# A change to a kernel

A Trainium2 kernel in raw Bass. Each change is traced through the code before it is run; then its result is given, and at the end why.

## The kernel

This version passes the check below. Parts that the changes do not touch are left out, as marked.

~~~python
from contextlib import ExitStack
import concourse.bass as bass
from concourse import mybir
# ... lines 4 to 9 stand in the diff
HALF = 512
CHUNK = 32
LN_EPS, RMS_EPS = 1e-5, 1e-6
# ... lines 13 to 25 stand in the diff
    F = (wpack.shape[2] - 1) // (2 + 1 / P)
    F = int(round(F))
    FT = F // P
    NT = N // P
    NCH = N // CHUNK
    TOP = 2
# ... lines 32 to 38 stand in the diff
    DH = D // H
    with ExitStack() as ctx:
        def sb(name, shape, dt=F32):
            return ctx.enter_context(nc.sbuf_tensor(name, shape, dt))
        def sem(name):
            return ctx.enter_context(nc.semaphore(name))
        hid_ps = ctx.enter_context(nc.psum_tensor("hid_ps", [P, 2, N], F32))
        y_ps = ctx.enter_context(nc.psum_tensor("y_ps", [P, N], F32))
        aux_ps = ctx.enter_context(nc.psum_tensor("aux_ps", [P, N], F32))
# ... lines 48 to 54 stand in the diff
        conv_w, conv_b = vec_sb[:, 0:4], vec_sb[:, 4:5]
        dt_bias, norm_scale, mix_col = vec_sb[:, 5:6], vec_sb[:, 6:7], vec_sb[:, 7:7 + H]
        rope_sb = sb("rope_sb", [P, 2, N])
        head_eye = sb("head_eye", [P, DH])
        mix_sb = sb("mix_sb", [P, H, DH])
        in_chunk = sb("in_chunk", [P, N])
        cum_cap = sb("cum_cap", [P, NCH])
        w_sb = sb("w_sb", [P, 2, TOP, PACK])
        f_stat = sb("f_stat", [P, NT, 6])
        f_mv = sb("f_mv", [P, NT, 2])
# ... lines 65 to 71 stand in the diff
        top_v = sb("top_v", [P, 8])
        top_i = sb("top_i", [P, 8], U32)
        top_d = sb("top_d", [P, 1])
        top_t = sb("top_t", [P, 1])
        coef = sb("coef", [P, 2, TOP])
        bias2a = sb("bias2a", [P, 1])
        bias2 = sb("bias2", [P, 2, 1])
        hid = sb("hid", [P, HBUF, N])
# ... lines 80 to 90 stand in the diff
        xs = sb("xs", [P, PAD + N])
        xc = sb("xc", [P, N])
        xc_tanh = sb("xc_tanh", [P, N])
        silu = sb("silu", [P, N])
        dt_e = sb("dt_e", [P, N])
        dt_raw = sb("dt_raw", [P, N])
        dt_t = sb("dt_t", [P, N])
        decay = sb("decay", [P, N])
        dstep = sb("dstep", [P, N])
        alpha = sb("alpha", [P, N])
        small = sb("small", [P, 2, NCH])
        small_e = sb("small_e", [P, 2, NCH])
        cumd = sb("cumd", [P, NCH])
        ncd = sb("ncd", [P, NCH])
        carry = sb("carry", [P, NCH])
        carry_p = sb("carry_p", [P, NCH])
        va = sb("va", [P, N])
        vb = sb("vb", [P, N])
        vr = sb("vr", [P, N])
        u = sb("u", [P, N])
        local = sb("local", [P, N])
        final = sb("final", [P, N])
        gate_t = sb("gate_t", [P, N])
        gated = sb("gated", [P, N])
        def first_of(t):
            return t[:, :].rearrange("p (c t) -> p c t", t=CHUNK)[:, :, 0]
# ... lines 117 to 124 stand in the diff
        f_stats_step, f_aggr_done = sem("f_stats_step"), sem("f_aggr_done")
        f_var_eps, f_rstd_done, f_norm_done = sem("f_var_eps"), sem("f_rstd_done"), sem("f_norm_done")
        f_turned, zt_ready, zsum_ready, zwide_ready = (
            sem("f_turned"), sem("zt_ready"), sem("zsum_ready"), sem("zwide_ready"))
# ... lines 129 to 134 stand in the diff
        m_stats_step, m_aggr_done, m_pool_step = sem("m_stats_step"), sem("m_aggr_done"), sem("m_pool_step")
        m_h_done, m_norm_done, x_plus_h = sem("m_h_done"), sem("m_norm_done"), sem("x_plus_h")
        m_turned, xs_ready, xs_clipped, conv_step = (
            sem("m_turned"), sem("xs_ready"), sem("xs_clipped"), sem("conv_step"))
        silu_tanh, silu_done = sem("silu_tanh"), sem("silu_done")
        dt_up, dt_exp, dt_ln, dt_done = sem("dt_up"), sem("dt_exp"), sem("dt_ln"), sem("dt_done")
        decay_sum, decay_done, dstep_done, first_done = (
            sem("decay_sum"), sem("decay_done"), sem("dstep_done"), sem("first_done"))
        cumd_done, ncd_done, small_done = sem("cumd_done"), sem("ncd_done"), sem("small_done")
        alpha_exp, small_exp, alpha_done = sem("alpha_exp"), sem("small_exp"), sem("alpha_done")
        v_up, v_cos, vs_up, v_sin, v_rot, u_ready = (
            sem("v_up"), sem("v_cos"), sem("vs_up"), sem("v_sin"), sem("v_rot"), sem("u_ready"))
        local_done, carry_done, carry_scaled, u_seeded, final_done = (
# ... lines 148 to 162 stand in the diff
            def load_x(b):
                sp.dma_start(xt[:, b, :, :], x[b].rearrange("(t p) d -> p t d", p=P)).then_inc(x_in[b], 16)
            def load_experts(q):
                if q >= 2:
# ... lines 167 to 190 stand in the diff
        def _(pool):
            pool.dma_start(proj_sb[:, :, :], proj.rearrange("p (k n) -> p k n", n=P)).then_inc(proj_in, 16)
            pool.dma_start(rope_sb[:, :, :], rope.rearrange("k p n -> p k n")).then_inc(rope_in, 16)
            nc.gpsimd.memset(ident[:, :], 0.0).then_inc(made_ident, 1)
# ... lines 195 to 201 stand in the diff
            nc.gpsimd.memset(small[:, 1, 0:1], 0.0).then_inc(made_const, 1)
            nc.gpsimd.memset(cum_cap[:, :], CUM_DECAY_MAX).then_inc(made_const, 1)
            def pass_rstd(q):
                pool.wait_ge(f_aggr_done, NT * (q + 1))
                if q:
# ... lines 207 to 236 stand in the diff
                nc.gpsimd.tensor_tensor(xb, xb, m_h[:, :, :], ALU.add).then_inc(x_plus_h, 1)
            def mixer_input(b):
                pool.wait_ge(v_cos, b + 1)
                pool.wait_ge(v_sin, b + 1)
                if b:
                    pool.wait_ge(final_done, b)
                nc.gpsimd.tensor_tensor(vr[:, :], va[:, :], vb[:, :], ALU.add).then_inc(v_rot, 1)
                pool.wait_ge(v_rot, b + 1)
                pool.wait_ge(dt_done, b + 1)
                nc.gpsimd.tensor_tensor(u[:, :], vr[:, :], dt_t[:, :], ALU.mult).then_inc(u_ready, 1)
            pool.wait_ge(made_const, 2)
            pass_rstd(0)
            nc.gpsimd.memset(in_chunk[:, :], 1.0).then_inc(made_const, 1)
# ... lines 250 to 265 stand in the diff
            def turn_z(q):
                act.wait_ge(f_turned, q + 1)
                if q >= 2:
# ... lines 269 to 286 stand in the diff
                                     bias=bias).then_inc(hid_ready, 1)
            def pass_out(q):
                act.wait_ge(hid_used, SLOTS * (q + 1))
                act.wait_ge(bias2_ready, q + 1)
                if q:
                    act.wait_ge(y_turned, q)
                nc.scalar.activation(yt[:, :], y_ps[:, :], ACT.Identity,
                                     bias=bias2[:, q % 2, :]).then_inc(yt_ready, 1)
            def mixer_scale(b):
                act.wait_ge(m_turned, b + 1)
                if b:
                    act.wait_ge(conv_step, 4 * b)
                nc.scalar.activation(xs[:, PAD:], aux_ps[:, :], ACT.Copy, scale=norm_scale).then_inc(xs_ready, 1)
            def mixer_silu(b):
# ... lines 301 to 304 left out
            def mixer_dt(b):
# ... lines 306 to 308 left out
                nc.scalar.preload_act_table_set("natural_log_exp_and_others")
                nc.scalar.activation(dt_e[:, :], aux_ps[:, :], ACT.Exp, bias=dt_bias).then_inc(dt_exp, 1)
                act.wait_ge(dt_exp, b + 1)
                nc.scalar.activation(dt_raw[:, :], dt_e[:, :], ACT.Ln, bias=1.0).then_inc(dt_ln, 1)
            def mixer_decay(b):
                act.wait_ge(dstep_done, b + 1)
                if b:
                    act.wait_ge(final_done, b)
                nc.scalar.preload_act_table_set("natural_log_exp_and_others")
                nc.scalar.activation(alpha[:, :], dstep[:, :], ACT.Exp).then_inc(alpha_exp, 1)
                act.wait_ge(small_done, b + 1)
                nc.scalar.activation(small_e[:, :, :], small[:, :, :], ACT.Exp).then_inc(small_exp, 1)
            def mixer_gate(b):
                act.wait_ge(gate_up, b + 1)
# ... lines 323 to 369 stand in the diff
                    pe.wait_ge(w2_scaled, TOP * (q + 1))
                    if q:
                        pe.wait_ge(yt_ready, q)
                w2 = w_sb[:, q % 2, k, W2_AT + f * P:W2_AT + (f + 1) * P]
                for h in range(2):
                    cols = slice(h * HALF, (h + 1) * HALF)
                    last = nc.tensor.matmul(y_ps[:, cols], w2, hid[:, slot % HBUF, cols],
                                            start=t == 0, stop=t == SLOTS - 1)
                last.then_inc(hid_used, 1)
            reader = []
            def take_aux(*next_reader):
                if reader:
                    pe.wait_ge(*reader.pop())
                reader.append(next_reader)
            def turn(tiles):
                for t in range(NT):
                    last = nc.tensor.transpose(aux_ps[:, t * P:(t + 1) * P], tiles(t), ident[:, :])
                return last
            def project(w, src):
                for h in range(2):
                    cols = slice(h * HALF, (h + 1) * HALF)
                    last = nc.tensor.matmul(aux_ps[:, cols], w, src[:, cols], start=True, stop=True)
# ... lines 392 to 398 stand in the diff
                take_aux(logits_read, q + 1)
                nc.tensor.matmul(aux_ps[:, 0:E], zsum_wide[:, :], gate_sb[:, :],
                                 start=True, stop=True).then_inc(logits_up, 1)
            def post(q):
                pe.wait_ge(yt_ready, q + 1)
                take_aux(x_updated, q + 1)
                turn(lambda t: yt[:, t * P:(t + 1) * P]).then_inc(y_turned, 1)
            def mixer_norm(b):
                pe.wait_ge(m_norm_done, NT * (b + 1))
                take_aux(xs_ready, b + 1)
# ... lines 409 to 414 stand in the diff
                take_aux(v_cos, b + 1)
                project(proj_sb[:, 1, :], silu).then_inc(v_up, 1)
            def mixer_vs(b):
                take_aux(v_sin, b + 1)
                project(proj_sb[:, 2, :], silu).then_inc(vs_up, 1)
            def mixer_gate(b):
                take_aux(gate_tanh, b + 1)
# ... lines 422 to 427 stand in the diff
                pe.wait_ge(gated_done, b + 1)
                take_aux(x_mixed, b + 1)
                for t in range(NT):
                    cols = slice(t * P, (t + 1) * P)
                    last = nc.tensor.matmul(aux_ps[:, cols], gated[:, cols], proj_sb[:, 4, :],
                                            start=True, stop=True)
# ... lines 434 to 467 stand in the diff
            V = nc.vector
            def pass_stats(q):
                b = q % B
                if q < B:
                    dve.wait_ge(x_in[b], 16)
                else:
                    dve.wait_ge(x_mixed, b + 1)
# ... lines 475 to 480 stand in the diff
                    V.bn_aggr(f_mv[:, t, :], f_stat[:, t, :]).then_inc(f_aggr_done, 1)
            def pass_normalise(q):
                dve.wait_ge(f_rstd_done, q + 1)
                if q:
                    dve.wait_ge(f_turned, q)
                dve.wait_ge(f_aggr_done, NT * (q + 1))
# ... lines 487 to 497 stand in the diff
                dve.wait_ge(logits_read, q + 1)
# ... lines 499 to 505 stand in the diff
                V.tensor_tensor(top_d[:, :], top_v[:, 0:1], top_v[:, 1:2], ALU.subtract).then_inc(diff_ready, 1)
            def coefficients(q):
                dve.wait_ge(tanh_ready, q + 1)
                for k in range(TOP):
# ... lines 510 to 516 stand in the diff
                dve.wait_ge(bias2a_ready, q + 1)
                V.scalar_tensor_tensor(bias2[:, q % 2, :], b2[1], coef[:, q % 2, 1:2], bias2a[:, :],
                                       ALU.mult, ALU.add).then_inc(bias2_ready, 1)
            def update_x(q):
                dve.wait_ge(y_turned, q + 1)
                xb = xt[:, q % B, :, :].rearrange("p t d -> p (t d)")
                V.tensor_tensor(xb, aux_ps[:, :], xb, ALU.add).then_inc(x_updated, 1)
            def mixer_stats(b):
                dve.wait_ge(x_updated, b + 1)
# ... lines 526 to 550 stand in the diff
                dve.wait_ge(xs_clipped, b + 1)
                V.tensor_scalar(xc[:, :], xs[:, 0:N], conv_w[:, 0:1], conv_b, ALU.mult, ALU.add).then_inc(conv_step, 1)
                for k in range(1, 4):
                    dve.wait_ge(conv_step, 4 * b + k)
                    V.scalar_tensor_tensor(xc[:, :], xs[:, k:k + N], conv_w[:, k:k + 1], xc[:, :],
                                           ALU.mult, ALU.add).then_inc(conv_step, 1)
            def mixer_silu(b):
                dve.wait_ge(silu_tanh, b + 1)
                if b:
                    dve.wait_ge(gate_up, b)
                V.scalar_tensor_tensor(silu[:, :], xc_tanh[:, :], 1.0, xc[:, :],
                                       ALU.add, ALU.mult).then_inc(silu_done, 1)
            def mixer_decay(b):
# ... lines 564 to 568 left out
                V.tensor_tensor_scan(decay[:, :], in_chunk[:, :], dt_t[:, :], 0.0,
                                     ALU.mult, ALU.add).then_inc(decay_sum, 1)
# ... lines 571 to 575 left out
                V.tensor_tensor(dstep[:, 1:N], decay[:, 0:N - 1], decay[:, 1:N], ALU.subtract).then_inc(dstep_done, 1)
                if b:
                    dve.wait_ge(small_exp, b)
                V.tensor_scalar(small[:, 0, :], first_of(decay), -1.0, None, ALU.mult).then_inc(first_done, 1)
                V.tensor_tensor_scan(cumd[:, :], last_of(decay), cum_cap[:, :], 0.0,
                                     ALU.add, ALU.min).then_inc(cumd_done, 1)
                dve.wait_ge(cumd_done, b + 1)
                V.tensor_scalar(ncd[:, :], cumd[:, :], cumd[:, 0:1], DECAY_MAX,
                                ALU.subtract, ALU.min).then_inc(ncd_done, 1)
                dve.wait_ge(ncd_done, b + 1)
                V.tensor_tensor(small[:, 1, 1:NCH], ncd[:, 0:NCH - 1], ncd[:, 1:NCH],
                                ALU.subtract).then_inc(small_done, 1)
            def mixer_cos(b):
# ... lines 589 to 591 left out
                V.tensor_tensor(va[:, :], aux_ps[:, :], rope_sb[:, 0, :], ALU.mult).then_inc(v_cos, 1)
            def mixer_sin(b):
                dve.wait_ge(vs_up, b + 1)
                V.tensor_tensor(vb[:, :], aux_ps[:, :], rope_sb[:, 1, :], ALU.mult).then_inc(v_sin, 1)
            def mixer_scan(b):
# ... lines 597 to 600 left out
                V.tensor_tensor_scan(local[:, :], alpha[:, :], u[:, :], 0.0, ALU.mult, ALU.add).then_inc(local_done, 1)
                dve.wait_ge(local_done, b + 1)
                dve.wait_ge(small_exp, b + 1)
                V.tensor_tensor_scan(carry[:, 1:NCH], last_of(local)[:, 0:NCH - 1], small_e[:, 1, 1:NCH], 0.0,
                                     ALU.add, ALU.mult).then_inc(carry_done, 1)
                dve.wait_ge(carry_done, b + 1)
                V.tensor_tensor(carry_p[:, 1:NCH], carry[:, 1:NCH], small_e[:, 0, 1:NCH],
                                ALU.mult).then_inc(carry_scaled, 1)
                dve.wait_ge(carry_scaled, b + 1)
                V.tensor_tensor(first_of(u)[:, 1:NCH], first_of(u)[:, 1:NCH], carry_p[:, 1:NCH],
                                ALU.add).then_inc(u_seeded, 1)
# ... lines 612 to 614 left out
                V.tensor_tensor_scan(final[:, :], alpha[:, :], u[:, :], 0.0, ALU.mult, ALU.add).then_inc(final_done, 1)
            def mixer_gated(b):
                dve.wait_ge(gate_tanh, b + 1)
                dve.wait_ge(heads_up, b + 1)
                if b:
                    dve.wait_ge(out_up, b)
                V.scalar_tensor_tensor(gated[:, :], gate_t[:, :], 1.0, aux_ps[:, :],
                                       ALU.add, ALU.mult).then_inc(gated_done, 1)
            def mixer_add(b):
                dve.wait_ge(out_up, b + 1)
                dve.wait_ge(x_plus_h, b + 1)
                xb = xt[:, b, :, :].rearrange("p t d -> p (t d)")
                V.tensor_tensor(xb, aux_ps[:, :], xb, ALU.add).then_inc(x_mixed, 1)
            pass_stats(0)
            pass_normalise(0)
            dve.wait_ge(made_const, 2)
# ... lines 631 to 641 stand in the diff
            for m in range(H):
                V.tensor_scalar(mix_sb[:, m, :], head_eye[:, :], mix_col[:, m:m + 1], None,
                                ALU.mult).then_inc(made_mix, 1)
# ... lines 645 to 683 stand in the diff
    import numpy as np
    import concourse.bacc as bacc
    from concourse.bass_utils import run_bass_kernel_spmd
    def arr(a):
        return np.ascontiguousarray(np.asarray(a))
    x = arr(L0_attn_x)
    B, N, D = x.shape
    H = L0_attn_head_mix.shape[0]
    dh = D // H
    E, _, F = L0_ffn_w1.shape
    ft = F // D
# ... lines 695 to 701 stand in the diff
    vecs = np.concatenate([arr(L0_attn_conv_w).reshape(D, -1), arr(L0_attn_conv_b)[:, None],
                           arr(L0_attn_dt_bias)[:, None], arr(L0_attn_norm_scale)[:, None],
                           np.repeat(arr(L0_attn_head_mix), dh, axis=0)], axis=1)
    inv = (1.0 / np.float32(10000.0) ** (np.arange(0, dh, 2, dtype=np.float32) / np.float32(dh))).astype(np.float32)
    ang = (np.arange(N, dtype=np.float32)[None, :] * inv[:, None]).astype(np.float32).astype(np.float64)
    cos, sin = np.cos(ang), np.sin(ang)
    rope = np.stack([np.tile(np.concatenate([cos, cos]), (H, 1)),
                     np.tile(np.concatenate([-sin, sin]), (H, 1))]).astype(np.float32)
    ins = {"x_dram": x, "wpack_dram": wpack, "gate_w_dram": arr(L0_ffn_gate_w), "proj_dram": proj,
           "vecs_dram": vecs, "rope_dram": rope}
    from concourse import mybir as mb
    nc = bacc.Bacc("TRN2", target_bir_lowering=False, num_devices=1)
    aps = []
    for name in list(ins):
        a = ins[name] = np.ascontiguousarray(ins[name])
        aps.append(nc.dram_tensor(name, a.shape, mb.dt.from_np(a.dtype), kind="ExternalInput").ap())
# ... lines 718 to 721 left out
~~~

## The check

Each version is built for the chip and then run in the instruction-level simulator with its race detector on. The run must end, and the outputs must be finite and agree with the reference within bounds. A version can fail by a data race, a semaphore race, a deadlock, NaN or inf, wrong values, a read of memory that it has not written, or a refusal by the build. The simulator fills memory that was never written with NaN and refuses most reads of bytes that still belong to an earlier tile.

## Change 1, to the kernel above

~~~diff
--- before.py
+++ after.py
@@ -4,6 +4,7 @@
 ALU = mybir.AluOpType
 ACT = mybir.ActivationFunctionType
 F32 = mybir.dt.float32
+F32R = mybir.dt.float32r
 U32 = mybir.dt.uint32
 AX_X = mybir.AxisListType.X
 P = 128
@@ -13,13 +14,12 @@
 XN_MAX = 60000.0
 DT_MIN, DT_MAX = 0.001, 2.0
 DECAY_MAX, CUM_DECAY_MAX = 20.0, 80.0
-LAG = 1
-POST = 1
-MIX_NORM = 4
-MIX_DT, MIX_V, MIX_VS, MIX_GATE = 7, 8, 9, 10
-MIX_HEADS = 12
-MIX_OUT = 14
-PRE_NORM, PRE_ROUTE = 2, 3
+POST = 3
+MIX_NORM = 9
+MIX_DT, MIX_V, MIX_VS, MIX_GATE = 15, 17, 18, 20
+MIX_HEADS = 24
+MIX_OUT = 27
+PRE_NORM, PRE_ROUTE = 5, 7
 def macaron_kernel(nc, x, wpack, gate_w, proj, vecs, rope, out):
     B, N, D = x.shape
     E = gate_w.shape[1]
@@ -32,7 +32,7 @@
     SLOTS = TOP * FT
     PASSES = 2 * B
     PACK = wpack.shape[2]
-    W2_AT, B1_AT, B2_AT = F, 2 * F, 2 * F + FT
+    B1_AT, W2_AT, B2_AT = F, F + FT, 2 * F + FT
     HBUF = 4
     assert D == P and N == 2 * HALF and PACK == 2 * F + FT + 1
     H = vecs.shape[1] - 4 - 3
@@ -48,7 +48,7 @@
         xt = sb("xt", [P, B, NT, D])
         ident = sb("ident", [P, P])
         ones = sb("ones", [P, P])
-        neg_half = sb("neg_half", [P, NT])
+        neg_half = sb("neg_half", [P, 2, NT])
         gate_sb = sb("gate_sb", [P, E])
         proj_sb = sb("proj_sb", [P, 5, P])
         vec_sb = sb("vec_sb", [P, 7 + H])
@@ -65,7 +65,8 @@
         f_ve = sb("f_ve", [P, NT])
         f_rstd = sb("f_rstd", [P, NT])
         f_tok = sb("f_tok", [P, NT, D])
-        zt = sb("zt", [P, 2, N])
+        z_hi, z_lo = sb("z_hi", [P, 2, N], F32R), sb("z_lo", [P, 2, N], F32R)
+        w1_hi, w1_lo = sb("w1_hi", [P, 2, TOP, F], F32R), sb("w1_lo", [P, 2, TOP, F], F32R)
         zsum = sb("zsum", [P, 1])
         zsum_wide = sb("zsum_wide", [P, P])
         logit = sb("logit", [P, E])
@@ -80,11 +81,8 @@
         yt = sb("yt", [P, N])
         m_stat = sb("m_stat", [P, NT, 6])
         m_mv = sb("m_mv", [P, NT, 2])
-        m_ve = sb("m_ve", [P, NT])
-        m_rstd = sb("m_rstd", [P, NT])
-        m_sq = sb("m_sq", [P, NT])
-        m_ms = sb("m_ms", [P, NT])
-        m_rms = sb("m_rms", [P, NT])
+        m_var = sb("m_var", [P, 2, NT])
+        m_inv = sb("m_inv", [P, 2, NT])
         m_h = sb("m_h", [P, NT, D])
         m_tok = sb("m_tok", [P, NT, D])
         PAD = 3
@@ -117,8 +115,10 @@
         def last_of(t):
             return t[:, :].rearrange("p (c t) -> p c t", t=CHUNK)[:, :, CHUNK - 1]
         x_in = [sem(f"x_in{b}") for b in range(B)]
-        proj_in, rope_in, small_in = sem("proj_in"), sem("rope_in"), sem("small_in")
-        w_in = [sem(f"w_in{i}") for i in range(2)]
+        x_in_tail = sem("x_in_tail")
+        proj_in, rope_in, small_in, vecs_in = sem("proj_in"), sem("rope_in"), sem("small_in"), sem("vecs_in")
+        w1_in = [sem(f"w1_in{i}") for i in range(2)]
+        w2_in = [sem(f"w2_in{i}") for i in range(2)]
         out_done = sem("out_done")
         made_ident, made_const, made_proj, made_mix = (
             sem("made_ident"), sem("made_const"), sem("made_proj"), sem("made_mix"))
@@ -129,6 +129,7 @@
         logits_up, logits_read, top_ready = sem("logits_up"), sem("logits_read"), sem("top_ready")
         index_ready, diff_ready, tanh_ready, coef_ready = (
             sem("index_ready"), sem("diff_ready"), sem("tanh_ready"), sem("coef_ready"))
+        zlo_ready, w1_hi_ready, w1_lo_ready = sem("zlo_ready"), sem("w1_hi_ready"), sem("w1_lo_ready")
         bias2a_ready, bias2_ready, w2_scaled = sem("bias2a_ready"), sem("bias2_ready"), sem("w2_scaled")
         hid_up, hid_ready, hid_used = sem("hid_up"), sem("hid_ready"), sem("hid_used")
         yt_ready, y_turned, x_updated = sem("yt_ready"), sem("y_turned"), sem("x_updated")
@@ -148,15 +149,20 @@
             sem("local_done"), sem("carry_done"), sem("carry_scaled"), sem("u_seeded"), sem("final_done"))
         gate_up, gate_tanh, heads_up, gated_done, out_up, x_mixed = (
             sem("gate_up"), sem("gate_tanh"), sem("heads_up"), sem("gated_done"), sem("out_up"), sem("x_mixed"))
-        LAST = PASSES * SLOTS + LAG + POST + 1
-        def after_pass(slot, offset):
-            q, r = divmod(slot - offset, SLOTS)
+        PERIOD = 2 * SLOTS
+        LAST = PASSES * PERIOD + POST + 2
+        def after_pass(step, offset):
+            q, r = divmod(step - offset, PERIOD)
             return [q - 1] if r == 0 and 1 <= q <= PASSES else []
-        def mixer_at(slot, offset):
-            return [b for b in after_pass(slot, offset) if b < B]
-        def before_pass(slot, offset):
-            q, r = divmod(slot - offset, SLOTS)
+        def mixer_at(step, offset):
+            return [b for b in after_pass(step, offset) if b < B]
+        def before_pass(step, offset):
+            q, r = divmod(step - offset, PERIOD)
             return [q + 1] if r == 0 and 0 <= q < PASSES - 1 else []
+        def up_at(step):
+            return [step // 2] if step % 2 == 0 and step // 2 < PASSES * SLOTS else []
+        def down_at(step):
+            return [step // 2 - 1] if step % 2 == 1 and 1 <= step // 2 <= PASSES * SLOTS else []
         block = ctx.enter_context(nc.Block())
         @block.sync
         def _(sp):
@@ -167,24 +173,27 @@
                     sp.wait_ge(hid_used, SLOTS * (q - 1))
                     sp.wait_ge(bias2_ready, q - 1)
                 sp.wait_ge(index_ready, q + 1)
+                src = []
                 for k in range(TOP):
                     e = sp.value_load(top_i[0:1, k:k + 1], min_val=0, max_val=E - 1)
-                    src = wpack[bass.ds(e, 1), :, :].rearrange("e p n -> p (e n)")
-                    sp.dma_start(w_sb[:, q % 2, k, :], src).then_inc(w_in[q % 2], 16)
-            load_x(0)
+                    src.append(wpack[bass.ds(e, 1), :, :].rearrange("e p n -> p (e n)"))
+                    sp.dma_start(w_sb[:, q % 2, k, 0:W2_AT], src[k][:, 0:W2_AT]).then_inc(w1_in[q % 2], 16)
+                for k in range(TOP):
+                    sp.dma_start(w_sb[:, q % 2, k, W2_AT:], src[k][:, W2_AT:]).then_inc(w2_in[q % 2], 16)
+            x0 = x[0].rearrange("(t p) d -> p t d", p=P)
+            sp.dma_start(xt[:, 0, 0:NT // 2, :], x0[:, 0:NT // 2, :]).then_inc(x_in[0], 16)
             sp.dma_start(gate_sb[:, :], gate_w).then_inc(small_in, 16)
-            sp.dma_start(vec_sb[:, :], vecs).then_inc(small_in, 16)
             load_x(1)
             load_experts(0)
             load_x(2)
             load_x(3)
-            for slot in range(LAST):
-                for q in after_pass(slot, POST + 1):
+            for step in range(LAST):
+                for q in after_pass(step, POST + 1):
                     if q >= B:
                         sp.wait_ge(x_updated, q + 1)
                         sp.dma_start(out[q - B].rearrange("(t p) d -> p t d", p=P),
                                      xt[:, q - B, :, :]).then_inc(out_done, 16)
-                for q in before_pass(slot, PRE_ROUTE):
+                for q in before_pass(step, PRE_ROUTE):
                     load_experts(q)
             sp.wait_ge(out_done, 16 * B)
         @block.gpsimd
@@ -195,7 +204,7 @@
             pool.wait_ge(made_ident, 1)
             nc.gpsimd.affine_select(out=ident[:, :], in_=ident[:, :], compare_op=ALU.not_equal, fill=1.0,
                                     base=0, pattern=[[-1, P]], channel_multiplier=1).then_inc(made_ident, 1)
-            nc.gpsimd.memset(neg_half[:, :], -0.5).then_inc(made_const, 1)
+            nc.gpsimd.memset(neg_half[:, :, :], -0.5).then_inc(made_const, 1)
             nc.gpsimd.memset(ones[:, :], 1.0).then_inc(made_const, 1)
             nc.gpsimd.memset(xs[:, 0:PAD], 0.0).then_inc(made_const, 1)
             nc.gpsimd.memset(dstep[:, 0:1], 0.0).then_inc(made_const, 1)
@@ -207,30 +216,23 @@
                     pool.wait_ge(f_norm_done, NT * q)
                 nc.gpsimd.tensor_scalar(f_ve[:, :], f_mv[:, :, 1], LN_EPS, None, ALU.add).then_inc(f_var_eps, 1)
                 pool.wait_ge(f_var_eps, q + 1)
-                nc.gpsimd.tensor_tensor(f_rstd[:, :], f_ve[:, :], neg_half[:, :], ALU.pow).then_inc(f_rstd_done, 1)
+                nc.gpsimd.tensor_tensor(f_rstd[:, :], f_ve[:, :], neg_half[:, 0, :], ALU.pow).then_inc(f_rstd_done, 1)
             def scale_w2(q):
-                pool.wait_ge(w_in[q % 2], 16 * TOP * (q // 2 + 1))
+                pool.wait_ge(w2_in[q % 2], 16 * TOP * (q // 2 + 1))
                 pool.wait_ge(coef_ready, TOP * (q + 1))
                 for k in range(TOP):
                     w2 = w_sb[:, q % 2, k, W2_AT:W2_AT + F]
                     nc.gpsimd.tensor_scalar(w2, w2, coef[:, q % 2, k:k + 1], None, ALU.mult).then_inc(w2_scaled, 1)
-            STEPS = 6
             def mixer_rms(b):
-                n = STEPS * b
                 pool.wait_ge(m_aggr_done, NT * (b + 1))
                 if b:
-                    pool.wait_ge(m_norm_done, NT * b)
-                nc.gpsimd.tensor_scalar(m_ve[:, :], m_mv[:, :, 1], LN_EPS, None, ALU.add).then_inc(m_pool_step, 1)
-                pool.wait_ge(m_pool_step, n + 1)
-                nc.gpsimd.tensor_tensor(m_rstd[:, :], m_ve[:, :], neg_half[:, :], ALU.pow).then_inc(m_pool_step, 1)
-                pool.wait_ge(m_pool_step, n + 2)
-                nc.gpsimd.tensor_tensor(m_sq[:, :], m_rstd[:, :], m_rstd[:, :], ALU.mult).then_inc(m_pool_step, 1)
-                pool.wait_ge(m_pool_step, n + 3)
-                nc.gpsimd.tensor_tensor(m_ms[:, :], m_sq[:, :], m_mv[:, :, 1], ALU.mult).then_inc(m_pool_step, 1)
-                pool.wait_ge(m_pool_step, n + 4)
-                nc.gpsimd.tensor_scalar(m_ms[:, :], m_ms[:, :], RMS_EPS, None, ALU.add).then_inc(m_pool_step, 1)
-                pool.wait_ge(m_pool_step, n + 5)
-                nc.gpsimd.tensor_tensor(m_rms[:, :], m_ms[:, :], neg_half[:, :], ALU.pow).then_inc(m_pool_step, 1)
+                    pool.wait_ge(m_h_done, NT * b)
+                nc.gpsimd.tensor_scalar(m_var[:, 0, :], m_mv[:, :, 1], LN_EPS, None, ALU.add).then_inc(m_pool_step, 1)
+                nc.gpsimd.tensor_scalar(m_var[:, 1, :], m_mv[:, :, 1], 1.0 + RMS_EPS, LN_EPS * RMS_EPS,
+                                        ALU.mult, ALU.add).then_inc(m_pool_step, 1)
+                pool.wait_ge(m_pool_step, 3 * b + 2)
+                nc.gpsimd.tensor_tensor(m_inv[:, :, :], m_var[:, :, :], neg_half[:, :, :],
+                                        ALU.pow).then_inc(m_pool_step, 1)
             def mixer_residual(b):
                 pool.wait_ge(m_h_done, NT * (b + 1))
                 xb = xt[:, b, :, :]
@@ -250,16 +252,16 @@
             pool.wait_ge(made_const, 7)
             nc.gpsimd.memset(first_of(in_chunk), 0.0).then_inc(made_const, 1)
             scale_w2(0)
-            for slot in range(LAST):
-                for q in before_pass(slot, PRE_NORM - 1):
+            for step in range(LAST):
+                for q in before_pass(step, PRE_NORM - 3):
                     pass_rstd(q)
-                for b in mixer_at(slot, POST):
+                for b in mixer_at(step, POST):
                     mixer_rms(b)
-                for b in mixer_at(slot, POST + 1):
+                for b in mixer_at(step, POST + 3):
                     mixer_residual(b)
-                for q in before_pass(slot, PRE_ROUTE + 2):
+                for q in before_pass(step, PRE_ROUTE + 4):
                     scale_w2(q)
-                for b in mixer_at(slot, MIX_VS):
+                for b in mixer_at(step, MIX_VS):
                     mixer_input(b)
         @block.scalar
         def _(act):
@@ -269,18 +271,23 @@
                     act.wait_ge(hid_up, SLOTS * (q - 1))
                 if q:
                     act.wait_ge(zwide_ready, q)
-                nc.scalar.activation(zt[:, q % 2, :], aux_ps[:, :], ACT.Copy,
+                nc.scalar.activation(z_hi[:, q % 2, :], aux_ps[:, :], ACT.Copy,
                                      accum_out=zsum[:, :]).then_inc(zt_ready, 1)
             def top_tanh(q):
                 act.wait_ge(diff_ready, q + 1)
                 nc.scalar.activation(top_t[:, :], top_d[:, :], ACT.Tanh, scale=0.5 / N).then_inc(tanh_ready, 1)
+            def split_w1(q):
+                act.wait_ge(w1_in[q % 2], 16 * TOP * (q // 2 + 1))
+                if q >= 2:
+                    act.wait_ge(hid_up, SLOTS * (q - 1))
+                for k in range(TOP):
+                    nc.scalar.activation(w1_hi[:, q % 2, k, :], w_sb[:, q % 2, k, 0:F],
+                                         ACT.Copy).then_inc(w1_hi_ready, 1)
             def gelu(slot):
                 q, t = divmod(slot, SLOTS)
                 act.wait_ge(hid_up, slot + 1)
                 if slot >= HBUF:
                     act.wait_ge(hid_used, slot - HBUF + 1)
-                if t == 0:
-                    act.wait_ge(w_in[q % 2], 16 * TOP * (q // 2 + 1))
                 k, f = divmod(t, FT)
                 bias = w_sb[:, q % 2, k, B1_AT + f:B1_AT + f + 1]
                 nc.scalar.activation(hid[:, slot % HBUF, :], hid_ps[:, slot % 2, :], ACT.Gelu,
@@ -323,47 +330,58 @@
                 if b:
                     act.wait_ge(gated_done, b)
                 nc.scalar.activation(gate_t[:, :], aux_ps[:, :], ACT.Tanh, scale=0.5).then_inc(gate_tanh, 1)
-            act.wait_ge(small_in, 32)
-            act.wait_ge(made_const, 6)
+            x0 = x[0].rearrange("(t p) d -> p t d", p=P)
+            act.dma_start(xt[:, 0, NT // 2:, :], x0[:, NT // 2:, :]).then_inc(x_in_tail, 16)
+            act.dma_start(vec_sb[:, :], vecs).then_inc(vecs_in, 16)
             turn_z(0)
             top_tanh(0)
-            for slot in range(LAST):
-                for b in mixer_at(slot, MIX_DT):
+            split_w1(0)
+            act.wait_ge(vecs_in, 16)
+            act.wait_ge(made_const, 6)
+            for step in range(LAST):
+                for b in mixer_at(step, MIX_DT - 1):
                     mixer_silu(b)
-                if slot < PASSES * SLOTS:
+                for slot in up_at(step):
                     gelu(slot)
-                for q in after_pass(slot, POST - 1):
+                for q in after_pass(step, 1):
                     pass_out(q)
-                for q in before_pass(slot, PRE_NORM):
+                for q in before_pass(step, PRE_NORM):
                     turn_z(q)
-                for q in before_pass(slot, PRE_ROUTE):
+                for q in before_pass(step, PRE_ROUTE):
                     top_tanh(q)
-                for b in mixer_at(slot, MIX_NORM):
+                for q in before_pass(step, PRE_ROUTE + 4):
+                    split_w1(q)
+                for b in mixer_at(step, MIX_NORM):
                     mixer_scale(b)
-                for b in mixer_at(slot, MIX_DT):
+                for b in mixer_at(step, MIX_DT):
                     mixer_dt(b)
-                for b in mixer_at(slot, MIX_V + 1):
+                for b in mixer_at(step, MIX_V + 3):
                     mixer_decay(b)
-                for b in mixer_at(slot, MIX_GATE):
+                for b in mixer_at(step, MIX_GATE):
                     mixer_gate(b)
         @block.tensor
         def _(pe):
             def up(slot):
-                q, t = divmod(slot, SLOTS)
+                q, t = divmod(step, SLOTS)
                 k, f = divmod(t, FT)
+                if f == 0:
+                    pe.wait_ge(w1_hi_ready, TOP * q + k + 1)
+                    pe.wait_ge(w1_lo_ready, TOP * q + k + 1)
                 if t == 0:
-                    pe.wait_ge(w_in[q % 2], 16 * TOP * (q // 2 + 1))
                     pe.wait_ge(zt_ready, q + 1)
+                    pe.wait_ge(zlo_ready, q + 1)
                 if slot >= 2:
                     pe.wait_ge(hid_ready, slot - 1)
-                w1 = w_sb[:, q % 2, k, f * P:(f + 1) * P]
-                for h in range(2):
-                    cols = slice(h * HALF, (h + 1) * HALF)
-                    last = nc.tensor.matmul(hid_ps[:, slot % 2, cols], w1, zt[:, q % 2, cols],
-                                            start=True, stop=True)
+                rows = slice(f * P, (f + 1) * P)
+                hi, lo = w1_hi[:, q % 2, k, rows], w1_lo[:, q % 2, k, rows]
+                for w, z, first, end in ((hi, z_hi, True, False), (hi, z_lo, False, False), (lo, z_hi, False, True)):
+                    for h in range(2):
+                        cols = slice(h * HALF, (h + 1) * HALF)
+                        last = nc.tensor.matmul(hid_ps[:, slot % 2, cols], w, z[:, q % 2, cols],
+                                                start=first, stop=end)
                 last.then_inc(hid_up, 1)
             def down(slot):
-                q, t = divmod(slot, SLOTS)
+                q, t = divmod(step, SLOTS)
                 k, f = divmod(t, FT)
                 pe.wait_ge(hid_ready, slot + 1)
                 if t == 0:
@@ -392,7 +410,7 @@
                 return last
             def pre_norm(q):
                 pe.wait_ge(f_norm_done, NT * (q + 1))
-                take_aux(zt_ready, q + 1)
+                take_aux(zlo_ready, q + 1)
                 turn(lambda t: f_tok[:, t, :]).then_inc(f_turned, 1)
             def pre_route(q):
                 pe.wait_ge(zwide_ready, q + 1)
@@ -409,6 +427,8 @@
                 turn(lambda t: m_tok[:, t, :]).then_inc(m_turned, 1)
             def mixer_dt(b):
                 pe.wait_ge(silu_done, b + 1)
+                if b == 0:
+                    pe.wait_ge(made_proj, 1)
                 take_aux(dt_exp, b + 1)
                 project(proj_sb[:, 0, :], silu).then_inc(dt_up, 1)
             def mixer_v(b):
@@ -422,6 +442,8 @@
                 project(proj_sb[:, 3, :], silu).then_inc(gate_up, 1)
             def mixer_heads(b):
                 pe.wait_ge(final_done, b + 1)
+                if b == 0:
+                    pe.wait_ge(made_mix, H)
                 take_aux(gated_done, b + 1)
                 project(mix_sb[:, :, :].rearrange("p m d -> p (m d)"), final).then_inc(heads_up, 1)
             def mixer_out(b):
@@ -434,34 +456,32 @@
                 last.then_inc(out_up, 1)
             pe.wait_ge(made_ident, 2)
             pre_norm(0)
-            pe.wait_ge(small_in, 32)
+            pe.wait_ge(small_in, 16)
             pre_route(0)
-            pe.wait_ge(made_proj, 1)
-            pe.wait_ge(made_mix, H)
-            for slot in range(LAST):
-                if slot < PASSES * SLOTS:
+            for step in range(LAST):
+                for slot in up_at(step):
                     up(slot)
-                if LAG <= slot < PASSES * SLOTS + LAG:
-                    down(slot - LAG)
-                for q in after_pass(slot, POST):
+                for slot in down_at(step):
+                    down(slot)
+                for q in after_pass(step, POST):
                     post(q)
-                for q in before_pass(slot, PRE_NORM):
+                for q in before_pass(step, PRE_NORM):
                     pre_norm(q)
-                for q in before_pass(slot, PRE_ROUTE):
+                for q in before_pass(step, PRE_ROUTE):
                     pre_route(q)
-                for b in mixer_at(slot, MIX_NORM):
+                for b in mixer_at(step, MIX_NORM):
                     mixer_norm(b)
-                for b in mixer_at(slot, MIX_DT):
+                for b in mixer_at(step, MIX_DT):
                     mixer_dt(b)
-                for b in mixer_at(slot, MIX_V):
+                for b in mixer_at(step, MIX_V):
                     mixer_v(b)
-                for b in mixer_at(slot, MIX_VS):
+                for b in mixer_at(step, MIX_VS):
                     mixer_vs(b)
-                for b in mixer_at(slot, MIX_GATE):
+                for b in mixer_at(step, MIX_GATE):
                     mixer_gate(b)
-                for b in mixer_at(slot, MIX_HEADS):
+                for b in mixer_at(step, MIX_HEADS):
                     mixer_heads(b)
-                for b in mixer_at(slot, MIX_OUT):
+                for b in mixer_at(step, MIX_OUT):
                     mixer_out(b)
         @block.vector
         def _(dve):
@@ -475,6 +495,8 @@
                 if q:
                     dve.wait_ge(f_rstd_done, q)
                 for t in range(NT):
+                    if q == 0 and t == NT // 2:
+                        dve.wait_ge(x_in_tail, 16)
                     V.bn_stats(f_stat[:, t, :], xt[:, b, t, :]).then_inc(f_stats_step, 1)
                 for t in range(NT):
                     dve.wait_ge(f_stats_step, NT * q + t + 1)
@@ -487,11 +509,24 @@
                 for t in range(NT):
                     V.tensor_scalar(f_tok[:, t, :], xt[:, q % B, t, :], f_mv[:, t, 0:1], f_rstd[:, t:t + 1],
                                     ALU.subtract, ALU.mult).then_inc(f_norm_done, 1)
+            def split_z(q):
+                if q >= 2:
+                    dve.wait_ge(hid_up, SLOTS * (q - 1))
+                V.tensor_tensor(z_lo[:, q % 2, :], aux_ps[:, :], z_hi[:, q % 2, :].bitcast(F32),
+                                ALU.subtract).then_inc(zlo_ready, 1)
+            def split_w1(q):
+                if q >= 2:
+                    dve.wait_ge(hid_up, SLOTS * (q - 1))
+                for k in range(TOP):
+                    dve.wait_ge(w1_hi_ready, TOP * q + k + 1)
+                    V.tensor_tensor(w1_lo[:, q % 2, k, :], w_sb[:, q % 2, k, 0:F],
+                                    w1_hi[:, q % 2, k, :].bitcast(F32), ALU.subtract).then_inc(w1_lo_ready, 1)
             def widen_sum(q):
                 dve.wait_ge(zt_ready, q + 1)
                 if q:
                     dve.wait_ge(logits_up, q)
                 V.tensor_scalar(zsum_wide[:, :], ones[:, :], zsum[:, 0:1], None, ALU.mult).then_inc(zwide_ready, 1)
+                split_z(q)
             def route(q):
                 dve.wait_ge(logits_up, q + 1)
                 V.tensor_copy(logit[:, :], aux_ps[:, 0:E]).then_inc(logits_read, 1)
@@ -499,7 +534,7 @@
                 V.max(top_v[:, :], logit[:, :]).then_inc(top_ready, 1)
                 dve.wait_ge(top_ready, q + 1)
                 if q:
-                    dve.wait_ge(w_in[(q - 1) % 2], 16 * TOP * ((q - 1) // 2 + 1))
+                    dve.wait_ge(w2_in[(q - 1) % 2], 16 * TOP * ((q - 1) // 2 + 1))
                 V.max_index(top_i[:, :], top_v[:, :], logit[:, :]).then_inc(index_ready, 1)
                 if q:
                     dve.wait_ge(tanh_ready, q)
@@ -510,7 +545,7 @@
                     V.tensor_scalar(coef[:, q % 2, k:k + 1], top_t[:, :], 0.25 if k == 0 else -0.25, 0.25,
                                     ALU.mult, ALU.add).then_inc(coef_ready, 1)
             def out_bias(q):
-                dve.wait_ge(w_in[q % 2], 16 * TOP * (q // 2 + 1))
+                dve.wait_ge(w2_in[q % 2], 16 * TOP * (q // 2 + 1))
                 dve.wait_ge(coef_ready, TOP * (q + 1))
                 b2 = [w_sb[:, q % 2, k, B2_AT:B2_AT + 1] for k in range(TOP)]
                 V.tensor_scalar(bias2a[:, :], b2[0], coef[:, q % 2, 0:1], None, ALU.mult).then_inc(bias2a_ready, 1)
@@ -526,25 +561,23 @@
                 for t in range(NT):
                     V.bn_stats(m_stat[:, t, :], xt[:, b, t, :]).then_inc(m_stats_step, 1)
                 if b:
-                    dve.wait_ge(m_pool_step, 6 * b)
+                    dve.wait_ge(m_pool_step, 3 * b)
                 for t in range(NT):
                     dve.wait_ge(m_stats_step, NT * b + t + 1)
                     V.bn_aggr(m_mv[:, t, :], m_stat[:, t, :]).then_inc(m_aggr_done, 1)
             def mixer_normalise(b):
-                dve.wait_ge(m_pool_step, 6 * b + 2)
+                dve.wait_ge(m_pool_step, 3 * (b + 1))
                 dve.wait_ge(m_aggr_done, NT * (b + 1))
                 if b:
+                    dve.wait_ge(m_turned, b)
+                for t in range(NT):
+                    V.tensor_scalar(m_tok[:, t, :], xt[:, b, t, :], m_mv[:, t, 0:1], m_inv[:, 1, t:t + 1],
+                                    ALU.subtract, ALU.mult).then_inc(m_norm_done, 1)
+                if b:
                     dve.wait_ge(x_plus_h, b)
                 for t in range(NT):
-                    V.tensor_scalar(m_h[:, t, :], xt[:, b, t, :], m_mv[:, t, 0:1], m_rstd[:, t:t + 1],
+                    V.tensor_scalar(m_h[:, t, :], xt[:, b, t, :], m_mv[:, t, 0:1], m_inv[:, 0, t:t + 1],
                                     ALU.subtract, ALU.mult).then_inc(m_h_done, 1)
-                dve.wait_ge(m_pool_step, 6 * (b + 1))
-                if b:
-                    dve.wait_ge(m_turned, b)
-                for t in range(NT):
-                    dve.wait_ge(m_h_done, NT * b + t + 1)
-                    V.tensor_scalar(m_tok[:, t, :], m_h[:, t, :], m_rms[:, t:t + 1], None,
-                                    ALU.mult).then_inc(m_norm_done, 1)
             def mixer_conv(b):
                 dve.wait_ge(xs_ready, b + 1)
                 V.tensor_scalar(xs[:, PAD:], xs[:, PAD:], XN_MAX, -XN_MAX, ALU.min, ALU.max).then_inc(xs_clipped, 1)
@@ -631,11 +664,12 @@
             widen_sum(0)
             route(0)
             coefficients(0)
+            split_w1(0)
             dve.wait_ge(proj_in, 16)
             flat = proj_sb[:, :, :].rearrange("p k n -> p (k n)")
             V.tensor_scalar(flat, flat, 0.5, None, ALU.mult).then_inc(made_proj, 1)
             dve.wait_ge(made_ident, 2)
-            dve.wait_ge(small_in, 32)
+            dve.wait_ge(vecs_in, 16)
             V.tensor_reduce(head_eye[:, :], ident[:, :].rearrange("p (h d) -> p d h", d=DH), AX_X,
                             ALU.add).then_inc(made_proj, 1)
             dve.wait_ge(made_proj, 2)
@@ -645,39 +679,40 @@
             out_bias(0)
             dve.wait_ge(made_const, 8)
             dve.wait_ge(rope_in, 16)
-            for slot in range(LAST):
-                for q in before_pass(slot, PRE_NORM - 1):
+            for step in range(LAST):
+                for q in before_pass(step, PRE_NORM - 3):
                     pass_stats(q)
-                for q in after_pass(slot, POST):
+                for q in before_pass(step, PRE_NORM - 2):
+                    pass_normalise(q)
+                for q in after_pass(step, POST):
                     update_x(q)
-                for b in mixer_at(slot, POST):
+                for b in mixer_at(step, POST):
                     mixer_stats(b)
-                for q in before_pass(slot, PRE_NORM):
-                    pass_normalise(q)
-                for b in mixer_at(slot, POST + 1):
+                for b in mixer_at(step, POST + 1):
                     mixer_normalise(b)
-                for q in before_pass(slot, PRE_NORM):
+                for q in before_pass(step, PRE_NORM):
                     widen_sum(q)
-                for q in before_pass(slot, PRE_ROUTE):
+                for q in before_pass(step, PRE_ROUTE):
                     route(q)
                     coefficients(q)
-                for b in mixer_at(slot, MIX_NORM):
+                for q in before_pass(step, PRE_ROUTE + 4):
+                    split_w1(q)
+                    out_bias(q)
+                for b in mixer_at(step, MIX_NORM):
                     mixer_conv(b)
-                for b in mixer_at(slot, MIX_DT):
+                for b in mixer_at(step, MIX_DT - 1):
                     mixer_silu(b)
-                for q in before_pass(slot, PRE_ROUTE + 2):
-                    out_bias(q)
-                for b in mixer_at(slot, MIX_DT + 1):
+                for b in mixer_at(step, MIX_DT + 1):
                     mixer_decay(b)
-                for b in mixer_at(slot, MIX_V):
+                for b in mixer_at(step, MIX_V):
                     mixer_cos(b)
-                for b in mixer_at(slot, MIX_VS):
+                for b in mixer_at(step, MIX_VS):
                     mixer_sin(b)
-                for b in mixer_at(slot, MIX_HEADS - 1):
+                for b in mixer_at(step, MIX_HEADS - 2):
                     mixer_scan(b)
-                for b in mixer_at(slot, MIX_HEADS):
+                for b in mixer_at(step, MIX_HEADS):
                     mixer_gated(b)
-                for b in mixer_at(slot, MIX_OUT):
+                for b in mixer_at(step, MIX_OUT):
                     mixer_add(b)
 def kernel(L0_attn_x, L0_attn_norm_scale, L0_attn_conv_w, L0_attn_conv_b, L0_attn_in_proj_w, L0_attn_dt_bias,
            L0_attn_head_mix, L0_attn_out_proj_w, L0_ffn_gate_w, L0_ffn_w1, L0_ffn_b1, L0_ffn_w2, L0_ffn_b2):
@@ -695,7 +730,7 @@
     w2 = arr(L0_ffn_w2).reshape(E, ft, D, D).transpose(0, 2, 1, 3).reshape(E, D, F)
     b1 = arr(L0_ffn_b1).reshape(E, ft, D).transpose(0, 2, 1)
     b2 = arr(L0_ffn_b2)[:, :, None]
-    wpack = np.concatenate([arr(L0_ffn_w1), w2, b1, b2], axis=2)
+    wpack = np.concatenate([arr(L0_ffn_w1), b1, w2, b2], axis=2)
     win = arr(L0_attn_in_proj_w)
     swapped = win[:, D:2 * D].reshape(D, H, 2, dh // 2)[:, :, ::-1, :].reshape(D, D)
     proj = np.concatenate([win[:, :2 * D], swapped, win[:, 2 * D:], arr(L0_attn_out_proj_w)], axis=1)
~~~

### Trace

1. Hunks in order.
 - Constants: `F32R` added; `LAG` removed; `POST` and the `MIX_*`/`PRE_*` offsets rescaled to half-slot steps.
 - Layout: `B1_AT, W2_AT` become F and F + FT; `neg_half` becomes [P, 2, NT].
 - Buffers: `zt` becomes `z_hi`/`z_lo`; `w1_hi`/`w1_lo` are new; `m_ve` to `m_rms` become `m_var`, `m_inv`.
 - Semaphores: `x_in_tail`, `vecs_in`, `w1_in`/`w2_in` for `w_in`, `zlo_ready`, `w1_hi_ready`, `w1_lo_ready`.
 - Schedule: `PERIOD = 2 * SLOTS`, `up_at`, `down_at`.
 - SP: expert loads split in two; x[0] loaded in halves.
 - Pool: `scale_w2` waits on `w2_in`; `mixer_rms` has three increments.
 - ACT: `turn_z` writes `z_hi`; `split_w1` added; `gelu` loses its `w_in` wait; two DMAs added.
 - PE: `up` issues three products per half; `up` and `down` now open with `divmod(step, SLOTS)`; the mixers gain first-trip waits.
 - DVE: `split_z`, `split_w1` added; `mixer_normalise` reordered.
 - Host: `wpack` packed as w1, b1, w2, b2.

2. Layout. Host order w1 (F), b1 (FT), w2 (F), b2 (1) gives offsets 0, F, F + FT, 2F + FT, which equal `B1_AT, W2_AT, B2_AT`. The first load covers `0:W2_AT`, so w1 and b1; the second covers w2 and b2. `gelu` reads b1 after `hid_up`, which follows the PE's `w1_hi_ready` wait, itself behind `act.wait_ge(w1_in[q % 2], 16 * TOP * (q // 2 + 1))`. The removed `w_in` wait in `gelu` is thus covered when the PE uses the right pass.

3. DMA counts. For q = 0 each of `w1_in[0]` and `w2_in[0]` receives 2 × 16 = 32, and the waits ask for 16 × 2 × 1 = 32. The Trainium skill's DMA page says only the full count means that all data landed; the waits use that. The x[0] halves have separate semaphores, with `x_in_tail` waited at `t == NT // 2`. `vecs_in` is waited by ACT before its loop and by DVE before `mix_col`.

4. Mixer statistics. Pool increments `m_pool_step` by 3 per b: two scalar operations, a wait for `3 * b + 2`, then the pow. DVE waits `3 * (b + 1)` before using `m_inv`. The product (var + 1e-5)(1) with the RMS term reduces to var(1 + RMS_EPS) + LN_EPS·RMS_EPS, so that algebra is consistent. Reuse of `m_inv` is guarded by `m_h_done >= NT * b`; `m_h` is the later user in DVE order.

5. New operands. `z_lo` is aux PSUM minus `z_hi` in SBUF: one PSUM input on VectorE, which is allowed. `w1_lo` takes two SBUF inputs starting at partition 0, so the same quadrant. The `take_aux(zlo_ready, q + 1)` keeps the PE from overwriting aux before the DVE read. `split_z` follows `widen_sum`'s wait on `zt_ready`, so `z_hi` is written first. F is not printed as a number, so no space total can be formed.

6. `up_at` and `down_at`. Step 0 gives up slot 0; step 1 gives none; step 2 gives slot 1; step 3 gives down slot 0; step 5 gives down slot 1. So a slot is about step/2. What do the bodies decode? `up(slot)` and `down(slot)` both contain `q, t = divmod(step, SLOTS)`. The name `step` resolves to the enclosing loop variable of the tensor block, so it builds. But the pass and tile come from the step, not the slot.

7. First trip of `down`: step 3, slot 0. With SLOTS at least 4, q = 0 and t = 3. Every down step is odd and SLOTS = 2 * FT is even, so t is always odd and `if t == 0:` never holds. Lost with it are `pe.wait_ge(w2_scaled, TOP * (q + 1))`, `pe.wait_ge(yt_ready, q)`, and `start=t == 0`, which is never true.

8. Is the w2 read ordered some other way? PE at step 3 has waited for `hid_ready >= 1`, `w1_hi_ready >= 1`, `w1_lo_ready >= 1`, `zt_ready`, `zlo_ready` and the logits chain. `w1_hi_ready` stands behind `w1_in` only. `w1_lo_ready` comes from DVE's `split_w1(0)`, issued before `out_bias(0)`, the first DVE wait on `w2_in`. None of these carries `w2_in` or `w2_scaled`. Pool's `scale_w2(0)` rewrites `w_sb[:, 0, k, W2_AT:W2_AT + F]` in place, and SP's second DMA writes the same bytes. The PE reads a w2 block there with only `hid_ready` as its gate: an unordered read against two writers. This holds on every schedule, whichever finishes first.

9. Does the issue order of w1 before w2 on SP help? No: it orders starts in the wrong direction for this, and the skill's DMA page says that completion is not FIFO per issuing engine. The race stands.

10. Later trips of `up`. At step 2 * SLOTS (slot SLOTS) q = 2 instead of 1 and t = 0. The PE waits for `w1_hi_ready >= 2 * 2 + 0 + 1 = 5`. ACT's `split_w1(2)` runs at step PERIOD + 11, after `gelu(SLOTS)` at step PERIOD, which needs `hid_up >= SLOTS + 1` from this very `up`. PE and ACT then wait for each other for ever. If SLOTS is 8, the same already occurs at step 8, where q = 1 needs `w1_hi_ready >= 3` from ACT's step 11. A hang is also certain, but met later than step 3.

11. Values. Missing `start` means `y_ps` is never cleared, and tiles 0, 2, 4 are paired with wrong hidden slots. On a chip these would be wrong sums, but neither gets as far as an output.

12. Ranking. The unguarded w2 read at step 3 is the first ordering fault in PE order and is certain in the ordering graph; the hang follows at step 8 or at latest step 2 * SLOTS. With the race detector on, the expected first report is the data race on `w_sb` between PE and Pool or the w2 DMA. A hang report is the main alternative, should races be reported only after a finished run.

Verdict before the run: it fails with a data race (chance of passing: 2 in 100).

### Result

The version failed with a data race.

~~~text
RaceCondition: Single-core race (core 0)
READ(w_sb) without proper synchronization with prior op WRITE(w_sb) that updates w2_in0 to 16, but this READ only waited on w2_in0 >= 0. The prior op is SDMA packets on HWDGE queue of SP (qSPDynamicHW) engines 0,1,2,3,4,5,6,7,8,9,10,11,12,13,14,15 (#5 on engine 0).
Prior Instruction I-88 :  SP DMACopy out=[dt.float32@w_sb_set+516:[[4116, 128], [1, 513]], R64[SP_bcreg0_lo:SP_bcreg0_hi]] in=[dt.float32@wpack_dram_set:R[SP_tmp_86][[1029, 128], [1, 513]], R64[SP_bcreg0_lo:SP_bcreg0_hi]] queue=qSPDynamicHW mode=Copy oob_is_err=True cce_op=AluOpType.bypass single_packet=False ant_dge_precooked=True  update:S[w2_in0]+=16
Current Instruction I-950 :  PE Matmult wait:S[hid_ready]>=1 out=[dt.float32@y_ps_set:[[1024, 128], [1, 512]]] in=[dt.float32@hid_set:[[4096, 128], [1, 512]], dt.float32@w_sb_set+900:[[4116, 128], [1, 128]]] start_tensor_calc=False stop_tensor_calc=False tile_size=(128, 128) tile_position=(0, 0) 
~~~

## Trying a fix

Steps 6 to 8 found it: offset 900 is 516 + 3 * 128, tile 3 of expert 0 at step 3, read after `hid_ready` >= 1 against SP's write counted by `w2_in0`. A repair must decode `slot` in `down`, and in `up`, which has the same slip.

~~~diff
--- before.py
+++ after.py
@@ -363,5 +363,5 @@
         def _(pe):
             def up(slot):
-                q, t = divmod(step, SLOTS)
+                q, t = divmod(slot, SLOTS)
                 k, f = divmod(t, FT)
                 if f == 0:
@@ -382,5 +382,5 @@
                 last.then_inc(hid_up, 1)
             def down(slot):
-                q, t = divmod(step, SLOTS)
+                q, t = divmod(slot, SLOTS)
                 k, f = divmod(t, FT)
                 pe.wait_ge(hid_ready, slot + 1)
~~~

Slot 0 of `down` now has t = 0, so it waits for `w2_scaled`, which follows both `w2_in` loads, and starts the sum in `y_ps`. Slot 8 of `up` runs at step 16 with q = 1, after both `split_w1` calls at step 11, so the hang goes too. The remaining risk is a fault hidden so far in the later mixer schedule or in the split float32r products; the printed waits for buffer reuse appear complete. Chance of passing: 92 in 100.

The patched version passed the check.

The run confirms both hunks together, with no race and no hang; it tested neither alone, and the patched version was not run on a chip. The patch cures the fault: `down` issues `pe.wait_ge(w2_scaled, TOP * (q + 1))` again and starts the `y_ps` sum. It gives up no part of the change. "tile 3 of expert 0" is inexact: k = 0 is the first chosen expert, whose number comes from `top_i[0:1, k:k + 1]`.

## Why change 1 failed

A read of bytes that a DMA writes is safe after a wait for the DMA's full completion count, made by the reader or by an engine whose later semaphore the reader waits for; the Trainium skill's DMA page says that a smaller count does not tell which bytes have landed. Before the change `down` decoded `slot`, so the `w2_scaled` wait protected the read, and against the DMA the `w_in` wait in `up` did so too. A chip would be harmed: the PE could read w2 before it lands or is scaled.

The trace in hindsight. The forecast of the trace was right, by the real cause. Steps 7 and 8 decided it.

Step 11 is false in "tiles 0, 2, 4 are paired with wrong hidden slots": `down` reads only odd w2 tiles (3, 5, 7, then 1), so w2 tiles 0, 2, 4 are never read there. Slot 0 pairs hidden tile 0 with w2 tile 3.

The layout in the message settles SLOTS = 8, so step 10's conditional case applies: at step 8 `up` needs `w1_hi_ready` ≥ 3, while ACT's `gelu(4)` waits for that `up`. That hang was not run; the patched version lacks it, since its `up` decodes `slot`. The message names the DMA write; it does not report the pair with the Pool write.

To carry over. When a loop counter is rescaled and helpers keep their own parameter, check which of the two names each helper decodes, and run the first trip to see whether waits under `if t == 0:` are still issued.
